# A change to a kernel

A Trainium2 kernel in raw Bass. Each change is traced through the code before it is run; then its result is given, and at the end why.

## The inputs

From the reference program:

~~~python
kernel_name = 'mk_adaln_d1_jaxref_r8_c929d4'
~~~

The reference program's inputs, by name, type and shape:

~~~text
L0_attn_x: float32 [16, 256, 128]
L0_attn_ln1_w: float32 [128]
L0_attn_Wq: float32 [128, 128]
L0_attn_Wk: float32 [128, 128]
L0_attn_Wv: float32 [128, 128]
L0_attn_rel_bias: float32 [32, 16]
L0_attn_scale: float32 [16]
L0_attn_Wo: float32 [128, 128]
L0_attn_ln2_w: float32 [128]
L0_attn_W1: float32 [128, 512]
L0_attn_W2: float32 [512, 128]
L0_ffn_gate_w: float32 [32, 128]
L0_ffn_w1: float32 [32, 128, 96]
L0_ffn_w3: float32 [32, 128, 96]
L0_ffn_w2: float32 [32, 96, 128]
L0_ffn_e_bias: float32 [32]
L0_c: float32 [16, 128]
L0_wmod: float32 [128, 768]
~~~

## The kernel

This version passes the check below. Parts that the changes do not touch are left out, as marked.

~~~python
from contextlib import ExitStack
import numpy as np
import concourse.bass as bass
from concourse import mybir
ALU = mybir.AluOpType
ACT = mybir.ActivationFunctionType
F32 = mybir.dt.float32
BF16 = mybir.dt.bfloat16
I32 = mybir.dt.int32
U32 = mybir.dt.uint32
AX_X = mybir.AxisListType.X
RMAX = bass.bass_isa.ReduceOp.max
P = 128
NB, SEQ, D = 16, 256, 128
TPB = SEQ // P
NT = NB * TPB
H, HD = 16, 8
HID = 512
NBUCKET, MAXDIST = 32, 128
NE, TOPK, INNER = 32, 4, 96
LN_EPS, RMS_EPS, KQ_EPS = 1e-5, 1e-6, 1e-6
MASKED = -1e30
SAFE = 80.0
RL = 3 * P
UNITS = H // 2
HW = SEQ + P
UW = 2 * HW
QH = 4
DW = 144
YROWS = NT * P * TOPK
REGION = NB * SEQ + P
DUMMY = NE * REGION
XTILES = NT * TOPK + NE
XG = 4
XSTEPS = XTILES // XG
GROUP = 4
NPAIR = NB // 2
S_A, S_B = 0, 2
PRE, CTX = 4, 6
def bucket_one_hot():
    out = np.zeros((NBUCKET, RL), np.float32)
    exact = NBUCKET // 2
    for d in range(1, SEQ):
        if d < exact:
            n = d
        else:
            big = np.log(np.float32(d) / np.float32(exact)) / np.float32(np.log(MAXDIST / exact))
            n = min(exact + int(np.float32(big * np.float32(NBUCKET - exact))), NBUCKET - 1)
        out[n, d + P - 1] = 1.0
    return out
def build(nc, x, ln1_w, Wq, Wk, Wv, rel_bias, scale, Wo, ln2_w, W1, W2, gate_w, w1, w3, w2, e_bias, c, wmod,
          onehot, out):
    ctx = ExitStack()
    with ctx:
        def sb(name, shape, dt=F32):
            return ctx.enter_context(nc.sbuf_tensor(name, shape, dt))
        def sem(name):
            return ctx.enter_context(nc.semaphore(name))
        def dram(name, shape):
            return nc.dram_tensor(name, shape, F32, kind="Internal").ap()
        mod_rows = dram("mod_rows", (NB, 6 * D))
        dist_row = dram("dist_row", (H, RL))
        dist_rep = dram("dist_rep", (H, P, RL))
        xs = dram("xs", (DUMMY + P, DW))
        ys = dram("ys", (YROWS, D))
        ident = sb("ident", [P, P])
        identb = sb("identb", [P, P], BF16)
        tri = sb("tri", [P, P], BF16)
        rest = sb("rest", [P, P], BF16)
        onesb = sb("onesb", [P, P], BF16)
        ones = sb("ones", [P, 1])
        iota_e = sb("iota_e", [P, NE])
        tile_no = sb("tile_no", [P, 2])
        wqkv = sb("wqkv", [P, 3 * D])
        wo = sb("wo", [P, D])
        w1s = sb("w1s", [P, HID])
        w2s = sb("w2s", [P, HID // P, D])
        ln1 = sb("ln1", [P, 1])
        ln2 = sb("ln2", [P, 1])
        gate = sb("gate", [NE, D])
        gateT = sb("gateT", [P, NE])
        ebias = sb("ebias", [P, NE])
        scol = sb("scol", [H, 1])
# ... lines 84 to 94 left out
        X = sb("X", [P, NT, D])
        Y = sb("Y", [P, NT, D])
        BIAS = sb("BIAS", [P, UNITS, UW])
# ... lines 98 to 106 left out
        XH = sb("XH", [P, TPB, D])
        hT = [sb(f"hT{i}", [P, SEQ]) for i in range(2)]
        HB = [sb(f"HB{i}", [P, TPB, D]) for i in range(2)]
        ssq = [sb(f"ssq{i}", [P, TPB]) for i in range(2)]
        hsq = sb("hsq", [P, TPB, D])
        QKN = sb("QKN", [P, 2 * TPB * P])
        QKR = sb("QKR", [P, 2 * TPB * P])
        sq = QKR
        RAW = [sb(f"RAW{i}", [P, TPB, 3 * D]) for i in range(2)]
        head_of = sb("head_of", [P, H])
        hmask = sb("hmask", [P, QH])
        QKT = sb("QKT", [P, GROUP * TPB * TOPK * DW])
        QM = [QKT[:, i * (QH + 1) * SEQ:i * (QH + 1) * SEQ + QH * SEQ].rearrange("p (j t) -> p j t", j=QH)
              for i in range(2)]
        KT = [QKT[:, i * (QH + 1) * SEQ + QH * SEQ:(i + 1) * (QH + 1) * SEQ] for i in range(2)]
        V = [sb(f"V{i}", [P, TPB, H, 32]) for i in range(2)]
        NARG = 2 * TPB * H + TPB
# ... lines 124 to 128 left out
        L = [sb(f"L{i}", [P, UW]) for i in range(2)]
        LM = sb("LM", [P, UW])
        PR = [sb(f"PR{i}", [P, UW]) for i in range(4)]
        YT = sb("YT", [P, H // 4, SEQ])
        rden = sb("rden", [P, TPB, H])
        YN = sb("YN", [P, TPB, D])
        YNT = sb("YNT", [P, SEQ])
        mT = [YT[:, 2 * i, :] for i in range(2)]
        YS = [YT[:, 2 * i + 1, :].rearrange("p (t d) -> p t d", t=TPB) for i in range(2)]
# ... lines 138 to 145 left out
        ROWS = [f.rearrange("p (t k w) -> p t k w", t=TPB, k=TOPK) for f in h2_flat]
# ... lines 147 to 153 left out
        OH = [sb(f"OH{i}", [P, TPB, TOPK, NE], BF16) for i in range(2)]
        OHT = sb("OHT", [P, TPB, TOPK, NE])
# ... lines 156 to 162 left out
        var_g = sb("var_g", [P, GROUP * TPB])
        tg = [sb(f"tg{i}", [P, GROUP * TPB]) for i in range(3)]
        place_no = sb("place_no", [P, NT * TOPK])
        pad_no = sb("pad_no", [P, 1])
        cnt = sb("cnt", [P, NE])
        cnti = sb("cnti", [P, NE], I32)
        ntile = sb("ntile", [P, NE])
        tend = sb("tend", [P, NE])
        onesf = sb("onesf", [P, NE])
        ge = sb("ge", [P, 2, NE])
        ge2 = sb("ge2", [P, 2, NE])
        tv = sb("tv", [P, 4])
        treg = sb("treg", [1, 4, P], I32)
        pad_row = sb("pad_row", [P, DW])
        over = sb("over", [P, NE])
        last_at = sb("last_at", [P, 2, NE])
        skip = sb("skip", [P, 2])
        twice = sb("twice", [P, 2 * P])
        xg = [PR[i][:, 0:XG * DW].rearrange("p (j w) -> p j w", w=DW) for i in range(4)]
        xgT = [V[1][:, i, :, :].rearrange("p h s -> p (h s)") for i in range(2)]
        sg = [L[i][:, 0:XG * INNER] for i in range(2)]
        aa = [QKN[:, 0:XG * INNER], QKR[:, 0:XG * INNER]]
        aT = [hid[1][:, 0:2, :].rearrange("p a b -> p (a b)"), YT[:, 2:4, :].rearrange("p a b -> p (a b)")]
        yo = [hid[1][:, 2:4, :].rearrange("p a b -> p (a b)"), YT[:, 0:2, :].rearrange("p a b -> p (a b)")]
        yidx = [sb(f"yidx{i}", [P, XG], I32) for i in range(2)]
        tag = [sb(f"tag{i}", [P, XG, 2]) for i in range(4)]
        G = [f[:, i * TPB * TOPK * D:(i + 1) * TPB * TOPK * D].rearrange("p (t k d) -> p t k d", t=TPB, k=TOPK)
             for f, n in ((w13, 6), (w2r[:, :, :].rearrange("p e d -> p (e d)"), 4)) for i in range(n)]
        acc = [V[0][:, :, :, :].rearrange("p t h s -> p (t h s)")[:, i * SEQ:(i + 1) * SEQ].rearrange(
            "p (t d) -> p t d", t=TPB) for i in range(4)]
        def summed_on_pe(b):
            return b % 3 != 2
        PS = ctx.enter_context(nc.psum_tensor("PS", [P, 8, 512], F32))
        names = """ld_c ld_wm ident_ready ld_x0 ld_x ld_w ld_v ld_b ld_e pool_c pool_s pool_n
            sc_act sc_dve sc_pe md_pe md_dve wr_mod ld_moda0 ld_moda ld_mod gt_pe gt_dve dr_pe dr_dve wr_dist
            rep_dist0 rep_dist1 rep_dist2 rep_dist3 ld_bias0 ld_bias1 ld_bias2 ld_bias3 bias0
            dve_s flag_ready hm_ready
# ... lines 200 to 204 left out
            m_s h_s rt_s rg_s h2_free h2_ready r_t r_tev r_lg r_th r_mask r_rank ln_ready xn_ready  pos_ready
             cnt_pe zero_ready zero_done  x_rows0 x_rows1 x_rows2 x_rows3  tv_pe tv_ready t_ready tw_pe tw_ready
            xt_pe xt_ev gu_pe sg_act a_dve at_pe at_act y_pe y_ev yst0 yst1 settled
             acc_s sum_s acc_ready ost0 ost1 ost2 ost3 ks_pe scat0 scat1 h2_copies""".split()
        names += [f"g_rows{i}" for i in range(len(G))] + [f"g_free{i}" for i in range(len(G))]
        s = {n: sem(n) for n in names}
        block = ctx.enter_context(nc.Block())
        def at(b, *batches):
            return isinstance(b, int) and b in batches
        def bank(b, n=512, m=0):
            return PS[:, b, m:m + n]
        def pair_of(b, n):
            return [(b, n), (b + 1, n + 1)]
        def all_turns(eng, turn):
            pairs = [pair_of(2 * k, 2 * (k % 2)) for k in range(NPAIR)] + [[]]
            turn(pairs[0], [], pairs[1], 0)
            turn(pairs[1], pairs[0], pairs[2], 1)
            turn(pairs[2], pairs[1], pairs[3], 2)
            with eng.Fori(0, NPAIR // 2 - 2) as four:
                b = four * 4
                turn(pair_of(b + 6, 2), pair_of(b + 4, 0), pair_of(b + 8, 0), four * 2 + 3)
                turn(pair_of(b + 8, 0), pair_of(b + 6, 2), pair_of(b + 10, 2), four * 2 + 4)
            turn(pairs[-2], pairs[-3], [], NPAIR - 1)
            turn([], pairs[-2], [], NPAIR)
        def settle(eng):
            eng.sem_inc(s["settled"], 1)
        class Steps:
            def __init__(self, eng, name, start=0, alone=False):
                self.eng, self.sem, self.n, self.at, self.alone = eng, s[name], start, 0, alone
            def __call__(self, ins):
                ins.then_inc(self.sem, 1)
                self.n += 1
                return ins
            def wait(self):
                self.eng.wait_ge(self.sem, self.at + self.n)
                if self.alone:
                    settle(self.eng)
        def rsqrt(eng, step, y, a, t1, t2, fused=True):
            step(eng.tensor_scalar(y.bitcast(I32), a.bitcast(I32), -0.5, float(0x5f3759df), ALU.mult, ALU.add))
            for _ in range(3):
                step.wait()
# ... lines 246 to 258 left out
        def mean_var(dve, step, n=NT, mean=mean, var=var, tmp=rstd, st1=st1, st2=st2):
            step.wait()
            step(dve.tensor_tensor(st1[:, 0:n], stats[:, 0:n, 1], stats[:, 0:n, 4], ALU.add))
            step(dve.tensor_tensor(st2[:, 0:n], stats[:, 0:n, 1], stats[:, 0:n, 4], ALU.subtract))
            step(dve.tensor_tensor(tmp[:, 0:n], stats[:, 0:n, 2], stats[:, 0:n, 5], ALU.add))
            step.wait()
            step(dve.tensor_scalar(mean[:, 0:n], st1[:, 0:n], 0.5, None, ALU.mult))
            step(dve.scalar_tensor_tensor(st2[:, 0:n], st2[:, 0:n], 0.25, st2[:, 0:n], ALU.mult, ALU.mult))
            step.wait()
            step(dve.scalar_tensor_tensor(var[:, 0:n], tmp[:, 0:n], 1.0 / D, st2[:, 0:n], ALU.mult, ALU.add))
        def load_many(engine, table, at, top, n=8):
            return nc.values_load_multi_w_load_instructions(
                table[:, bass.ds(at, n)], engines=[engine], min_val=0, max_val=top,
                skip_runtime_bounds_check_because="every entry is clamped where the table is made")[1]
        def row_stats(dve, step, src):
            for n in range(NT):
                last = dve.bn_stats(stats[:, n, :], src[:, n, :])
            step(last)
        def tok(buf, b, t=0, n=1):
            return buf[:, bass.ds(b * TPB + t, n), :]
        def tok1(buf, b, t):
            return tok(buf, b, t).rearrange("p a d -> p (a d)")
        @block.sync
        def _(sp):
# ... lines 283 to 297 left out
            def rows_of_mod(first, n):
                return bass.AP(mod_rows.tensor, first * 6 * D, [[0, P], [6 * D, n], [1, 2 * D]])
            sp.dma_start(moda[:, 0:4, :, :].rearrange("p b m d -> p b (m d)"), rows_of_mod(0, 4)).then_inc(s["ld_moda0"], 16)
            sp.wait_ge(s["wr_dist"], 16)
            def replicate(j):
                sp.dma_start(dist_rep[j::QH, :, :].rearrange("h p l -> p h l"),
                             bass.AP(dist_row.tensor, j * RL, [[0, P], [QH * RL, QH], [1, RL]])
                             ).then_inc(s[f"rep_dist{j}"], 16)
            def skew(j):
                sp.wait_ge(s[f"rep_dist{j}"], 16)
                heads = BIAS[:, 2 * j:2 * j + 2, :].rearrange("p u (i w) -> p (u i) w", w=HW)
                for first, w in ((0, SEQ), (SEQ, P)):
                    src = bass.AP(dist_rep.tensor, j * P * RL + P, [[RL - 1, P], [QH * P * RL, QH], [1, w]])
                    sp.dma_start(heads[:, :, first:first + w], src).then_inc(s[f"ld_bias{j}"], 16)
            replicate(0)
# ... lines 313 to 328 left out
            sp.wait_ge(s["zero_ready"], 1)
            sp.dma_start(bass.AP(xs.tensor, 0, [[DW, P], [REGION * DW, NE + 1], [1, DW]]),
                         pad_row[:, :].unsqueeze(1).to_broadcast([P, NE + 1, DW])).then_inc(s["zero_done"], 16)
            sp.wait_ge(s["h_ready"], NB)
            sp.dma_start(modb[:, :, :, :].rearrange("p b m d -> p b (m d)"),
                         bass.AP(mod_rows.tensor, 2 * D, [[0, P], [6 * D, NB], [1, 4 * D]])).then_inc(s["ld_mod"], 16)
            sp.wait_ge(s["l_ready"], NB * UNITS + 2)
            w13v = w13.rearrange("p (e g i) -> p e g i", e=NE, g=2)
# ... lines 337 to 340 left out
            def rows_at(i):
                return load_many(mybir.EngineType.SP, rows_of, i * XG, DUMMY)
            def load_pair(rows, buf):
                for j in range(2 * XG):
                    sp.dma_start(xg[buf + j // XG][:, j % XG, :],
                                 xs[bass.ds(rows[j], P), :]).then_inc(s[f"x_rows{buf + j // XG}"], 16)
            first, second = rows_at(0), rows_at(2)
            sp.wait_ge(s["scat0"], 16 * NT * TOPK // 2)
# ... lines 349 to 351 left out
            with sp.Fori(0, XSTEPS // 4 - 1) as four:
                i = four * 4
                for pair in range(2):
                    rows = rows_at(i + 2 * pair + 4)
                    sp.wait_ge(s["xt_ev"], i + 2 * pair + 2 + 2)
                    load_pair(rows, 2 * pair)
            for par in range(2):
                sp.wait_ge(s[f"yst{par}"], 16 * XG * XSTEPS // 2)
            ysv = ys[0:YROWS, :].rearrange("(b p t k) d -> b p (t k d)", b=NB, t=TPB, p=P)
            for b in range(NB):
                r = b % len(G)
# ... lines 363 to 366 left out
        def _(pool):
# ... lines 368 to 370 left out
            st(pool.memset(tri[:, :], 1.0))
            st(pool.memset(rest[:, :], 1.0))
            st.wait()
            for m in (ident, identb):
                last = pool.affine_select(out=m[:, :], in_=m[:, :], compare_op=ALU.not_equal, fill=1.0, base=0,
                                          pattern=[[-1, P]], channel_multiplier=1)
            last.then_inc(s["ident_ready"], 1)
            pool.affine_select(out=tri[:, :], in_=tri[:, :], compare_op=ALU.is_ge, fill=0.0, base=-1,
                               pattern=[[1, P]], channel_multiplier=-1)
            pool.affine_select(out=rest[:, :], in_=rest[:, :], compare_op=ALU.is_ge, fill=0.0, base=0,
                               pattern=[[-1, P]], channel_multiplier=1)
            pool.memset(onesb[:, :], 1.0)
            pool.memset(ones[:, :], 1.0)
            pool.memset(onesf[:, :], 1.0)
            pool.iota(iota_e[:, :], [[1, NE]], base=0, channel_multiplier=0, allow_small_or_imprecise_dtypes=True)
            pool.iota(tile_no[:, :], [[P, 2]], base=0, channel_multiplier=1, allow_small_or_imprecise_dtypes=True)
            pool.iota(place_no[:, :], [[P * TPB * TOPK, NB], [1, TPB * TOPK]], base=0, channel_multiplier=TPB * TOPK,
                      allow_small_or_imprecise_dtypes=True)
            pool.iota(pad_no[:, :], [[0, 1]], base=YROWS, channel_multiplier=1, allow_small_or_imprecise_dtypes=True)
            pool.memset(QKT[:, :], 0.0)
            pool.memset(V[0][:, :, :, :], 0.0)
            pool.memset(pad_row[:, :], 0.0)
            st(pool.memset(V[1][:, :, :, :], 0.0))
            st.wait()
            pool.tensor_copy(pad_row[:, D + 1:D + 2], pad_no[:, :]).then_inc(s["zero_ready"], 1)
            for v in V:
                last = pool.memset(v[:, :, :, HD:HD + 1], 1.0)
            last.then_inc(s["pool_c"], 1)
            nqk = 2 * TPB * H
            STEPS_N = 15
            def scale_h(b, par):
                pool.wait_ge(s["xh_ready"], b + 1)
                settle(pool)
                pool.tensor_tensor(HB[par][:, :, :], XH[:, :, :], moda[:, bass.ds(b, 1), 1, :].to_broadcast([P, TPB, D]),
                                   ALU.mult).then_inc(s["h_scaled"], 1)
            def shift_h(b, par):
                pool.wait_ge(s["h_scaled"], b + 1)
                settle(pool)
                pool.tensor_tensor(HB[par][:, :, :], HB[par][:, :, :],
                                   moda[:, bass.ds(b, 1), 0, :].to_broadcast([P, TPB, D]), ALU.add).then_inc(s["h_ready"], 1)
            def keep_h(b, par):
                pool.wait_ge(s["h_ready"], b + 1)
                settle(pool)
                pool.tensor_copy(tok(Y, b, 0, TPB), HB[par][:, :, :]).then_inc(s["h_kept"], 1)
            def h_rows(b, par):
                if b >= 2:
                    pool.wait_ge(s["hT_ready"], b - 1)
                    settle(pool)
                scale_h(b, par)
                shift_h(b, par)
                keep_h(b, par)
            def squares(b, par):
                pool.wait_ge(s["raw_done"], b + 1)
                settle(pool)
                qk = RAW[par][:, :, 0:2 * D].rearrange("p t (q d) -> p t q d", q=2)
                pool.tensor_tensor(sq[:, :].rearrange("p (q t d) -> p t q d", q=2, t=TPB), qk, qk,
                                   ALU.mult).then_inc(s["sq_done"], 1)
            def norms(b, hb=None, par=None):
                step = Steps(pool, "pool_n", alone=True)
                step.at = (b - 1) * STEPS_N
                pool.wait_ge(s["ss_ready"], b + 1)
# ... lines 432 to 437 left out
                step.wait()
                step(pool.tensor_scalar(rs[:, :].bitcast(I32), arg[:, :].bitcast(I32), -0.5, float(0x5f3759df),
                                        ALU.mult, ALU.add))
                for i in range(3):
# ... lines 442 to 458 left out
            def values(b, par):
                pool.wait_ge(s["rs_done"], b + 1)
                if not at(b, 0):
                    pool.wait_ge(s["pv_done"], (b - 1) * 4 + 2)
                settle(pool)
                for t in range(TPB):
                    last = pool.tensor_scalar(V[par][:, t, :, 0:HD].rearrange("p (g c) d -> p c g d", c=QH),
                                              RAW[par][:, t, 2 * D:3 * D].rearrange("p (c g d) -> p c g d", c=QH, g=QH),
                                              rs[:, nqk + t:nqk + t + 1], None, ALU.mult)
                last.then_inc(s["v_ready"], 1)
            def row_max(b, units):
                with pool.If(big == 1):
                    for u in units:
                        pool.wait_ge(s["g_in"], b * UNITS + u + 1)
                        settle(pool)
                        pool.partition_all_reduce(LM[:, :], L[u % 2][:, :], P, RMAX).then_inc(s["g_max"], 1)
# ... lines 475 to 508 left out
            for left in range(4, -1, -1):
                sequence(NB - 1 - left, left % 2 ^ 1, left)
            def scatter(g, first=False):
                for j in range(GROUP):
                    b = g * GROUP + j
# ... lines 514 to 516 left out
                    for t in range(TPB):
                        for k in range(TOPK):
                            pool.indirect_dma_start(
                                out=xs, out_offset=bass.IndirectOffsetOnAxis(
                                    ap=posi[j][:, t * TOPK + k:t * TOPK + k + 1], axis=0),
                                in_=ROWS[j][:, t, k, :], in_offset=None).then_inc(s[f"scat{j % 2}"], 16)
                    if not first or j > 0:
                        pool.wait_ge(s[f"scat{(j + 1) % 2}"], (g * GROUP + j + 1) // 2 * (TPB * TOPK * 16))
                        pool.sem_inc(s["h2_free"], 1)
            pool.wait_ge(s["zero_done"], 16)
            pool.sem_inc(s["h2_free"], GROUP)
            scatter(0, first=True)
            with pool.Fori(1, NB // GROUP) as g:
                scatter(g)
            def y_rows(i, par):
                pool.wait_ge(s["y_ev"], i + 1 + 2)
                settle(pool)
                for j in range(XG):
                    pool.indirect_dma_start(
                        out=ys, out_offset=bass.IndirectOffsetOnAxis(ap=yidx[par][:, j:j + 1], axis=0),
                        in_=yo[par][:, j * P:(j + 1) * P], in_offset=None, bounds_check=YROWS - 1,
                        oob_is_err=False).then_inc(s[f"yst{par}"], 16)
            with pool.Fori(0, XSTEPS // 2) as two:
                y_rows(two * 2, 0)
                y_rows(two * 2 + 1, 1)
        @block.scalar
        def _(act):
            xv = x.rearrange("b (t p) d -> p (b t) d", p=P)
            act.dma_start(X[:, 0:8, :], xv[:, 0:8, :]).then_inc(s["ld_x0"], 16)
            act.sem_inc(s["exp_done"], 2)
            act.wait_ge(s["ld_c"], 16)
            act.activation(cth[:, :], csb[:, :], ACT.Tanh, scale=0.5).then_inc(s["sc_act"], 1)
            for i in range(1, 4):
                act.dma_start(X[:, i * 8:(i + 1) * 8, :], xv[:, i * 8:(i + 1) * 8, :]).then_inc(s["ld_x"], 16)
            def make_hT(b, par):
                act.wait_ge(s["xt_done"], b + 1)
                if not at(b, 0, 1):
                    act.wait_ge(s["qkv_done"], b - 1)
                act.activation(hT[par][:, :], bank(CTX, SEQ), ACT.Copy)
                for t in range(TPB):
                    last = act.activation(hsq[:, t, :], HB[par][:, t, :], ACT.Square, accum_out=ssq[par][:, t:t + 1])
                last.then_inc(s["hT_ready"], 1)
            def raw(b, par):
                act.wait_ge(s["qkv_done"], b + 1)
                act.activation(RAW[par][:, :, :], PS[:, PRE:PRE + TPB, 0:3 * D], ACT.Copy).then_inc(s["raw_done"], 1)
            def qk_heads(b, par):
                act.wait_ge(s["qkt_done"], 2 * b + 1)
                act.activation(KT[par], bank(PRE, SEQ, SEQ), ACT.Copy)
                for j in range(2):
                    last = act.activation(QM[par][:, j, 0:SEQ - 1], bank(PRE, SEQ - 1, 1), ACT.Identity,
                                          scale=hmask[:, j:j + 1])
                last.then_inc(s["qkt_act"], 1)
            def exp(b, u):
                act.wait_ge(s["l_ready"], b * UNITS + u + 1 + 2)
                if u % 2 == 0:
                    act.wait_ge(s["pv_done"], b * 4 + u // 2 + 1)
                act.activation(PR[u % 4][:, :], L[u % 2][:, :], ACT.Exp).then_inc(s["exp_done"], 1)
            def context(b, half):
                act.wait_ge(s["pv_done"], b * 4 + 2 * half + 2 + 2)
                if half == 0 and not at(b, 0):
                    act.wait_ge(s["o2_done"], b)
                v = bank(CTX + half).rearrange("p (g t) -> p g t", t=SEQ)
                act.activation(YT[:, 2 * half:2 * half + 2, 1:SEQ], v[:, :, 0:SEQ - 1], ACT.Copy)
                act.activation(YT[:, 2 * half:2 * half + 2, 0:1], v[:, :, SEQ - 1:SEQ], ACT.Copy
                               ).then_inc(s["yt_ready"], 1)
            def yn_T(b):
                act.wait_ge(s["o4_done"], b + 1)
                act.activation(YNT[:, :], bank(CTX + 1, SEQ), ACT.Copy).then_inc(s["ynt_ready"], 1)
            def sequence(b, par, first=False, left=NB):
                exp(b, 0)
                exp(b, 1)
# ... lines 588 to 612 left out
            qk_heads(0, 0)
            sequence(0, 0, first=True)
            with act.Fori(0, 5) as two:
                b = two * 2 + 1
# ... lines 617 to 622 left out
            def stage(b, n):
                act.wait_ge(s["y_ready"], b + 1)
                if not at(b, 0, 1):
                    act.wait_ge(s["z_done"], b)
                act.activation(YS[n % 2], tok(Y, b, 0, TPB), ACT.Copy).then_inc(s["ys_staged"], 1)
            def m_evac(b, n):
                act.wait_ge(s["m_t"], b + 1)
                act.activation(mT[n % 2], bank(0, SEQ), ACT.Copy).then_inc(s["m_tev"], 1)
            def relu(b, n):
                act.wait_ge(s["m_hid"], b + 1)
                act.activation(hid[n % 2][:, :, :].rearrange("p (a c) t -> p a (c t)", a=2), PS[:, 1:3, :],
                               ACT.Relu).then_inc(s["relu_act"], 1)
            def normal(b, n, k):
                act.wait_ge(s["ln_ready"], k + 1)
                act.wait_ge(s["h2_free"], b + 1)
                for t in range(TPB):
                    c_ = (n % 2) * TPB + t
                    last = act.activation(H2[n][:, t, :], tok1(X, b, t), ACT.Identity, bias=nmr_g[:, c_:c_ + 1],
                                          scale=rstd_g[:, c_:c_ + 1])
                last.then_inc(s["xn_ready"], 1)
            def routed(b, n):
                act.wait_ge(s["r_t"], b + 1)
                act.activation(H2T[n % 2], bank(4, SEQ), ACT.Copy).then_inc(s["r_tev"], 1)
                act.wait_ge(s["r_lg"], b + 1)
                act.activation(th[n % 2][:, :, :].rearrange("p t e -> p (t e)"), bank(5, TPB * NE),
                               ACT.Tanh, scale=0.5).then_inc(s["r_th"], 1)
                act.activation(ROWS[n][:, :, 1:TOPK, 0:D], H2[n].unsqueeze(2).to_broadcast([P, TPB, TOPK - 1, D]),
                               ACT.Copy)
                act.activation(ROWS[n][:, :, :, D + 1], place_no[:, bass.ds(b * TPB * TOPK, TPB * TOPK)]
                               .rearrange("p (t k) -> p t k", t=TPB), ACT.Copy).then_inc(s["h2_copies"], 1)
# ... lines 653 to 672 left out
            def silu(i, par):
                act.wait_ge(s["gu_pe"], i + 1)
                act.wait_ge(s["a_dve"], i + 1)
                act.activation(sg[par].rearrange("p (a b i) -> p a b i", a=2, b=2),
                               PS[:, 2 + 2 * par:4 + 2 * par, 0:4 * INNER]
                               .rearrange("p a (b g i) -> p a b g i", b=2, g=2)[:, :, :, 0, :],
                               ACT.Silu).then_inc(s["sg_act"], 1)
            def a_T(i, par):
                act.wait_ge(s["at_pe"], i + 1)
                act.wait_ge(s["y_pe"], i + 1)
                act.activation(aT[par][0:INNER, :], PS[0:INNER, 2 + 2 * par, :], ACT.Copy).then_inc(s["at_act"], 1)
            act.sem_inc(s["at_act"], 2)
            def step(i, par, left=XSTEPS):
                if left >= 1:
                    silu(i + 1, 1 - par)
                a_T(i, par)
# ... lines 689 to 701 left out
        def _(pe):
# ... lines 703 to 708 left out
            pe.matmul(PS[0:NB, 2, :], scT[:, :], wm[:, 0:4 * D], start=True, stop=True)
            pe.matmul(PS[0:NB, 1, 0:2 * D], scT[:, :], wm[:, 4 * D:6 * D], start=True, stop=True).then_inc(s["md_pe"], 1)
            pe.wait_ge(s["ld_b"], 64)
            pe.matmul(PS[0:H, 3, 0:RL], relb[:, :], oneh[:, :], start=True, stop=True).then_inc(s["dr_pe"], 1)
            pe.wait_ge(s["ld_w"], 16 * 5)
            pe.transpose(bank(4, NE), gate[:, :], ident[0:NE, 0:NE]).then_inc(s["gt_pe"], 1)
            pe.wait_ge(s["gt_dve"], 1)
            def h_T(b, par):
                pe.wait_ge(s["h_ready"], b + 1)
                if not at(b, 0):
                    pe.wait_ge(s["hT_ready"], b)
                if not at(b, 0, 1, 2):
                    pe.wait_ge(s["yt_ready"], 2 * (b - 3) + 1)
                for t in range(TPB):
                    last = pe.transpose(bank(CTX, P, t * P), HB[par][:, t, :], ident[:, :])
                last.then_inc(s["xt_done"], 1)
            def qkv(b, par):
                pe.wait_ge(s["hT_ready"], b + 1)
                if at(b, 1):
                    pe.wait_ge(s["raw_done"], 1)
                elif not at(b, 0):
                    pe.wait_ge(s["qkt_act"], b - 1)
                    pe.wait_ge(s["qkt_dve"], b - 1)
                for t in range(TPB):
                    last = pe.matmul(bank(PRE + t, 3 * D), hT[par][:, t * P:(t + 1) * P], wqkv[:, :], start=True, stop=True)
                last.then_inc(s["qkv_done"], 1)
            def qk_T(b, raws):
                pe.wait_ge(s["qn_done"], b + 1)
                pe.wait_ge(s["raw_done"], raws)
                for qk in range(2):
                    for t in range(TPB):
                        last = pe.transpose(bank(PRE, P, qk * SEQ + t * P), QKN[:, (qk * TPB + t) * P:(qk * TPB + t + 1) * P],
                                            ident[:, :])
                last.then_inc(s["qkt_done"], 1)
                for t in range(TPB):
                    last = pe.transpose(bank(PRE + 1, P, t * P), QKN[:, t * P:(t + 1) * P], ident[:, :])
                last.then_inc(s["qkt_done"], 1)
# ... lines 746 to 782 left out
            def ctx_T(b, heads=None):
                pe.wait_ge(s["yt_ready"], 2 * b + 2)
                if heads is not None:
                    pe.wait_ge(s["qkt_act"], heads)
                    pe.wait_ge(s["qkt_dve"], heads)
                for t in range(TPB):
                    for g in range(H // 4):
                        last = pe.transpose(bank(PRE + t, P, g * P), YT[:, g, t * P:(t + 1) * P], ident[:, :])
                last.then_inc(s["o2_done"], 1)
            def yn_T(b):
                pe.wait_ge(s["o3_done"], b + 1)
                for t in range(TPB):
                    last = pe.transpose(bank(CTX + 1, P, t * P), YN[:, t, :], ident[:, :])
                last.then_inc(s["o4_done"], 1)
            def y_out(b):
                pe.wait_ge(s["ynt_ready"], b + 1)
                for t in range(TPB):
                    last = pe.matmul(bank(CTX + 1, P, SEQ + t * P), YNT[:, t * P:(t + 1) * P], wo[:, :], start=True, stop=True)
                last.then_inc(s["o5_done"], 1)
            def sequence(b, par, first=False, left=NB):
                if not first:
                    products(b - 1, 1 - par, 3)
# ... lines 805 to 830 left out
            pair(0, 0, 0)
            sequence(0, 0, first=True)
            pe.wait_ge(s["ld_v"], 16 * 9)
            with pe.Fori(0, 5) as two:
# ... lines 835 to 845 left out
            def m_transposes(b, n):
                pe.wait_ge(s["ys_staged"], b + 1)
                for t in range(TPB):
                    last = pe.transpose(bank(0, P, t * P), YS[n % 2][:, t, :], ident[:, :])
                last.then_inc(s["m_t"], 1)
            def hidden(b, n):
                pe.wait_ge(s["m_tev"], b + 1)
                for ch in range(HID // P):
                    last = pe.matmul(bank(1 + ch // 2, SEQ, (ch % 2) * SEQ), w1s[:, ch * P:(ch + 1) * P],
                                     mT[n % 2], start=True, stop=True)
                last.then_inc(s["m_hid"], 1)
            def mlp_out(b, n):
                pe.wait_ge(s["relu_act"], b + 1)
                pe.wait_ge(s["z_done"], b + 1)
                for t in range(TPB):
                    for ch in range(HID // P):
                        last = pe.matmul(bank(3, P, t * P), hid[n % 2][:, ch, t * P:(t + 1) * P], w2s[:, ch, :],
                                         start=(ch == 0), stop=(ch == HID // P - 1))
                last.then_inc(s["m_z"], 1)
            def logits(b, n):
                pe.wait_ge(s["h2_ready"], b + 1)
                for t in range(TPB):
                    last = pe.transpose(bank(4, P, t * P), H2[n][:, t, :], ident[:, :])
                last.then_inc(s["r_t"], 1)
                pe.wait_ge(s["r_tev"], b + 1)
                for t in range(TPB):
                    last = pe.matmul(bank(5, NE, t * NE), H2T[n % 2][:, t * P:(t + 1) * P], gateT[:, :],
                                     start=True, stop=True)
                last.then_inc(s["r_lg"], 1)
            def count(at, left, right, start=False):
                for k in range(TOPK):
                    last = pe.matmul(bank(6, NE, at * NE), left[:, :], right[:, k, :], start=start and k == 0, stop=True,
                                     skip_group_check=True)
                return last
            def all_before(n):
                count(0, rest, OH[n % 2][:, 0, :, :])
                return count(0, onesb, OH[n % 2][:, 1, :, :])
            def ranks(b, n):
                pe.wait_ge(s["r_mask"], b + 1)
                if not at(b, 0):
                    all_before(n + 1)
                    count(1, rest, OH[(n + 1) % 2][:, 1, :, :])
                count(0, tri, OH[n % 2][:, 0, :, :], start=at(b, 0))
                count(1, onesb, OH[n % 2][:, 0, :, :])
                count(1, tri, OH[n % 2][:, 1, :, :]).then_inc(s["r_rank"], 1)
# ... lines 891 to 910 left out
            hidden(0, 0)
            all_turns(pe, turn)
            pe.wait_ge(s["pos_ready"], NB)
            all_before(NB - 1).then_inc(s["cnt_pe"], 1)
            pe.wait_ge(s["tv_ready"], 1)
            for j in range(4):
                last = pe.matmul(PS[0:1, 1, j * P:(j + 1) * P], tv[:, j:j + 1], ident[:, :], start=True, stop=True)
            last.then_inc(s["tv_pe"], 1)
            for j in range(2):
                last = pe.matmul(bank(0, P, j * P), skip[:, j:j + 1].to_broadcast([P, P]), ident[:, :], start=True, stop=True)
            last.then_inc(s["tw_pe"], 1)
            pe.wait_ge(s["t_ready"], 1)
            pe.wait_ge(s["tw_ready"], 1)
            pe.wait_ge(s["ld_e"], 32)
            e_of = treg[0:1, 0:2, :].rearrange("p a b -> p (a b)")
            w2f = w2e[:, :, :].rearrange("i e d -> i (e d)")
            def rows_T(i, buf, turn):
                pe.wait_ge(s[f"x_rows{buf}"], 16 * XG * (turn + 1))
                pe.wait_ge(s["xt_ev"], i + 1)
                for j in range(XG):
                    last = pe.transpose(bank(buf % 2, P, j * P), xg[buf][:, j, 0:P], ident[:, :])
                last.then_inc(s["xt_pe"], 1)
            def gate_up(i, par, experts):
                pe.wait_ge(s["xt_ev"], i + 1 + 2)
                pe.wait_ge(s["a_dve"], i + 1)
                pe.wait_ge(s["at_act"], i + 1)
                settle(pe)
                for j, e in enumerate(experts):
                    last = pe.matmul(bank(2 + 2 * par + j // 2, 2 * INNER, (j % 2) * 2 * INNER),
                                     xgT[par][:, j * P:(j + 1) * P], w13[:, bass.ds(e * (2 * INNER), 2 * INNER)],
                                     start=True, stop=True)
                last.then_inc(s["gu_pe"], 1)
            def a_T(i, par):
                pe.wait_ge(s["a_dve"], i + 1 + 2)
                for j in range(XG):
                    last = pe.transpose(PS[0:INNER, 2 + 2 * par, j * P:(j + 1) * P], aa[par][:, j * INNER:(j + 1) * INNER],
                                        ident[:, :])
                last.then_inc(s["at_pe"], 1)
            def down(i, par, experts):
                pe.wait_ge(s["at_act"], i + 1 + 2)
                pe.wait_ge(s["y_ev"], i + 1)
                settle(pe)
                for j, e in enumerate(experts):
                    last = pe.matmul(bank(6 + par, P, j * P), aT[par][0:INNER, j * P:(j + 1) * P], w2f[:, bass.ds(e * D, D)],
                                     start=True, stop=True)
                last.then_inc(s["y_pe"], 1)
            pe.sem_inc(s["y_pe"], 2)
            def experts(i, n):
                return load_many(mybir.EngineType.PE, e_of, i * XG, NE - 1, n * XG)
            def eight_steps(i, turn, now=None, ahead=None, left=XSTEPS):
                first = now is not None
# ... lines 962 to 987 left out
            down(XSTEPS - 1, 1, experts(XSTEPS - 1, 1))
            pe.wait_ge(s["xt_ev"], XSTEPS + 2)
            pe.wait_ge(s["y_ev"], XSTEPS + 2)
            n = 0
# ... lines 992 to 1005 left out
        def _(dve):
            st = Steps(dve, "dve_s")
            dve.sem_inc(s["l_ready"], 2)
            dve.sem_inc(s["z_done"], 1)
            dve.sem_inc(s["xt_ev"], 2)
            dve.sem_inc(s["a_dve"], 2)
            dve.sem_inc(s["y_ev"], 2)
            def layer_stats(first, n):
                for i in range(first, first + n):
                    last = dve.bn_stats(stats[:, i, :], X[:, i, :])
                st(last)
# ... lines 1017 to 1033 left out
            def x_hat(b):
                if not at(b, 0):
                    dve.wait_ge(s["h_scaled"], b)
                for t in range(TPB):
                    last = dve.tensor_scalar(XH[:, t, :], tok1(X, b, t), mean[:, bass.ds(b * TPB + t, 1)],
                                              rstd[:, bass.ds(b * TPB + t, 1)], ALU.subtract, ALU.mult)
                last.then_inc(s["xh_ready"], 1)
            def sums(b, par):
                dve.wait_ge(s["sq_done"], b + 1)
                dve.tensor_reduce(nt1[:, 0:nqk], sq[:, :].rearrange("p (n d) -> p n d", d=HD), AX_X, ALU.add)
                dve.tensor_scalar(arg[:, nqk:], ssq[par][:, :], 1.0 / D, RMS_EPS, ALU.mult, ALU.add
                                  ).then_inc(s["ss_ready"], 1)
            def normalize_qk(b, par):
                dve.wait_ge(s["rs_done"], b + 1)
                for t in range(TPB):
                    last = dve.tensor_tensor(
                        QKN[:, :].rearrange("p (q t h d) -> p q t h d", q=2, t=TPB, h=H)[:, :, t, :, :],
                        RAW[par][:, t, 0:2 * D].rearrange("p (q h d) -> p q h d", q=2, h=H),
                        rs[:, 0:nqk].rearrange("p (q t h) -> p q t h", q=2, t=TPB)[:, :, t, :].unsqueeze(3)
                        .to_broadcast([P, 2, H, HD]), ALU.mult)
                last.then_inc(s["qn_done"], 1)
            def q_heads(b, par):
                dve.wait_ge(s["qkt_done"], 2 * b + 2)
                dve.tensor_tensor(QM[par][:, 2:QH, 0:SEQ - 1],
                                  bank(PRE + 1, SEQ - 1, 1).unsqueeze(1).to_broadcast([P, QH - 2, SEQ - 1]),
                                  hmask[:, 2:QH].unsqueeze(2).to_broadcast([P, QH - 2, SEQ - 1]), ALU.mult
                                  ).then_inc(s["qkt_dve"], 1)
# ... lines 1061 to 1065 left out
                def plus_bias():
                    return dve.tensor_tensor(L[u % 2][:, :].rearrange("p (j w) -> p j w", j=2), PS[:, at:at + 2, 0:HW],
                                             BIAS[:, u, :].rearrange("p (j w) -> p j w", j=2), ALU.add)
# ... lines 1069 to 1079 left out
            def normalize(b):
                dve.wait_ge(s["o2_done"], b + 1)
                v = PS[:, PRE:PRE + TPB, :].rearrange("p t (h s) -> p t h s", s=32)
                dve.reciprocal(rden[:, :, :], v[:, :, :, HD]).then_inc(s["c_s"], 1)
                dve.wait_ge(s["c_s"], b + 1)
                dve.tensor_tensor(YN[:, :, :].rearrange("p t (h d) -> p t h d", d=HD), v[:, :, :, 0:HD],
                                  rden[:, :, :].unsqueeze(3).to_broadcast([P, TPB, H, HD]), ALU.mult).then_inc(s["o3_done"], 1)
            def y_rows(b):
                dve.wait_ge(s["o5_done"], b + 1)
                dve.wait_ge(s["h_kept"], b + 1)
                dve.tensor_tensor(tok(Y, b, 0, TPB), bank(CTX + 1, SEQ, SEQ).rearrange("p (t d) -> p t d", t=TPB),
                                  tok(Y, b, 0, TPB), ALU.add).then_inc(s["y_ready"], 1)
                dve.wait_ge(s["y_ready"], b + 1)
                for t in range(TPB):
                    last = dve.bn_stats(stats[:, bass.ds(b * TPB + t, 1), :].rearrange("p a s -> p (a s)"), tok1(Y, b, t))
                if at(b, NB - 1):
                    st(last)
            def zero_bias(j):
                dve.wait_ge(s[f"ld_bias{j}"], 32)
                dve.memset(BIAS[:, 2 * j:2 * j + 2, :].rearrange("p u (i w) -> p u i w", w=P)[:, :, 1:6:3, P - 1], 0.0)
                dve.memset(BIAS[:, 2 * j:2 * j + 2, :].rearrange("p u (i w) -> p u i w", w=P)[:, :, 2:6:3, P - 1], 0.0
                           ).then_inc(s["bias0"], 1)
                dve.wait_ge(s["bias0"], j + 1)
            def sequence(b, par, first=False, left=NB):
                if first:
                    zero_bias(0)
# ... lines 1106 to 1231 left out
            STEPS_M, STEPS_R, STEPS_G = 4, 11, 17
# ... lines 1233 to 1251 left out
            def group_stats(g, n):
                step = Steps(dve, "rg_s")
                step.at = g * STEPS_G
                mean_var(dve, step, n, mean_g, var_g, tg[0], tg[1], tg[2])
                step.wait()
                step(dve.tensor_scalar(var_g[:, 0:n], var_g[:, 0:n], LN_EPS, None, ALU.add))
                step.wait()
                rsqrt(dve, step, rstd_g[:, 0:n], var_g[:, 0:n], tg[1][:, 0:n], tg[2][:, 0:n])
                step.wait()
                dve.scalar_tensor_tensor(nmr_g[:, 0:n], mean_g[:, 0:n], -1.0, rstd_g[:, 0:n], ALU.mult, ALU.mult
                                         ).then_inc(s["ln_ready"], 1)
                assert step.n == STEPS_G, step.n
            def modulated(b, n):
                step = Steps(dve, "h_s")
                step.at = b
                dve.wait_ge(s["xn_ready"], b + 1)
                step(dve.tensor_tensor(H2[n], H2[n], modb[:, bass.ds(b, 1), 2, :].to_broadcast([P, TPB, D]), ALU.mult))
                step.wait()
                dve.tensor_tensor(H2[n], H2[n], modb[:, bass.ds(b, 1), 1, :].to_broadcast([P, TPB, D]),
                                  ALU.add).then_inc(s["h2_ready"], 1)
# ... lines 1272 to 1311 left out
            def place(b, j):
# ... lines 1313 to 1320 left out
                step.wait()
                dve.scalar_tensor_tensor(posi[j][:, :], ids, float(REGION), rk[:, :], ALU.mult, ALU.add
                                         ).then_inc(s["pos_ready"], 1)
                assert step.n == STEPS_R, step.n
# ... lines 1325 to 1345 left out
            st.wait()
            st(dve.tensor_scalar(over[:, :], cnt[:, :], -float(P), 0.0, ALU.add, ALU.max))
            st(dve.tensor_scalar(cnti[:, :], cnt[:, :], float(P - 1), None, ALU.add))
            st.wait()
            st(dve.tensor_scalar(cnti[:, :], cnti[:, :], 7, None, ALU.logical_shift_right))
# ... lines 1351 to 1355 left out
            for j in range(2):
                last = dve.tensor_scalar(ge[:, j, :], tend[:, :], tile_no[:, j:j + 1], None, ALU.is_le)
            st(last)
            st.wait()
# ... lines 1360 to 1362 left out
            st(dve.tensor_reduce(tv[:, 2:4], ge2[:, :, :], AX_X, ALU.add))
            st(dve.tensor_scalar(nt1[:, 0:2], tv[:, 0:2], NE - 0.5, float(P), ALU.is_lt, ALU.mult))
            for j in range(2):
                last = dve.scalar_tensor_tensor(last_at[:, j, :], iota_e[:, :], tv[:, j:j + 1], over[:, :],
                                                ALU.is_equal, ALU.mult)
            st(last)
            st.wait()
            st(dve.tensor_tensor(nt2[:, 0:2], tile_no[:, :], tv[:, 2:4], ALU.subtract))
            st(dve.tensor_reduce(rk[:, 0:2], last_at[:, :, :], AX_X, ALU.add))
            st.wait()
            st(dve.tensor_tensor(wsum[:, :], nt2[:, 0:2], nt1[:, 0:2], ALU.mult))
            st.wait()
            st(dve.tensor_tensor(nt2[:, 0:2], wsum[:, :], rk[:, 0:2], ALU.min))
            st.wait()
            dve.tensor_tensor(skip[:, :], wsum[:, :], nt2[:, 0:2], ALU.subtract)
            st(dve.scalar_tensor_tensor(tv[:, 2:4], tv[:, 0:2], float(REGION), nt2[:, 0:2], ALU.mult, ALU.add))
            st.wait()
            dve.tensor_scalar(tv[:, 0:2], tv[:, 0:2], float(NE - 1), None, ALU.min).then_inc(s["tv_ready"], 1)
            dve.wait_ge(s["tv_pe"], 1)
            dve.tensor_copy(treg[:, :, :].rearrange("p a b -> p (a b)"), PS[0:1, 1, :]).then_inc(s["t_ready"], 1)
            dve.wait_ge(s["tw_pe"], 1)
            dve.tensor_scalar(twice[:, :], bank(0, 2 * P), tile_no[:, 0:1], float(2 * YROWS), ALU.is_gt, ALU.mult
                              ).then_inc(s["tw_ready"], 1)
            dve.wait_ge(s["tw_ready"], 1)
            def rows_ev(i, par, buf, first=False):
                dve.wait_ge(s["xt_pe"], i + 1)
                if not first:
                    dve.wait_ge(s["y_ev"], i - 4 + 1 + 2)
                dve.tensor_copy(tag[buf][:, :, :], xg[buf][:, :, D:D + 2])
                dve.tensor_copy(xgT[par], bank(par)).then_inc(s["xt_ev"], 1)
            def act_mul(i, par):
                dve.wait_ge(s["sg_act"], i + 1)
                dve.tensor_tensor(aa[par].rearrange("p (a b i) -> p a b i", a=2, b=2),
                                  sg[par].rearrange("p (a b i) -> p a b i", a=2, b=2),
                                  PS[:, 2 + 2 * par:4 + 2 * par, 0:4 * INNER]
                                  .rearrange("p a (b g i) -> p a b g i", b=2, g=2)[:, :, :, 1, :],
                                  ALU.mult).then_inc(s["a_dve"], 1)
            def y_evac(i, par, buf, turns=None):
                dve.wait_ge(s["y_pe"], i + 1 + 2)
                if turns is not None:
                    dve.wait_ge(s[f"yst{par}"], turns * (16 * XG))
                dve.tensor_tensor(yo[par].rearrange("p (j d) -> p j d", j=XG),
                                  bank(6 + par).rearrange("p (j d) -> p j d", j=XG),
                                  tag[buf][:, :, 0:1].to_broadcast([P, XG, D]), ALU.mult)
                dve.tensor_tensor(yidx[par][:, :], tag[buf][:, :, 1], twice[:, bass.ds(i * XG, XG)], ALU.max
                                  ).then_inc(s["y_ev"], 1)
            def step(i, n, turns, left=XSTEPS):
                if left >= 1:
                    act_mul(i + 1, (n + 1) % 2)
                if left >= 2:
                    rows_ev(i + 2, n % 2, (n + 2) % 4, first=at(i, 0, 1))
                if not at(i, 0):
                    y_evac(i - 1, (n + 1) % 2, (n + 3) % 4, None if at(i, 1, 2) else turns)
            for i in range(2):
                rows_ev(i, i, i, first=True)
            act_mul(0, 0)
            for i in range(4):
# ... lines 1420 to 1449 left out
NAMES = ["x", "ln1_w", "Wq", "Wk", "Wv", "rel_bias", "scale", "Wo", "ln2_w", "W1", "W2", "gate_w", "w1", "w3", "w2",
         "e_bias", "c", "wmod"]
def kernel(L0_attn_x, L0_attn_ln1_w, L0_attn_Wq, L0_attn_Wk, L0_attn_Wv, L0_attn_rel_bias, L0_attn_scale,
# ... lines 1453 to 1456 left out
    values = [L0_attn_x, L0_attn_ln1_w, L0_attn_Wq, L0_attn_Wk, L0_attn_Wv, L0_attn_rel_bias, L0_attn_scale,
              L0_attn_Wo, L0_attn_ln2_w, L0_attn_W1, L0_attn_W2, L0_ffn_gate_w, L0_ffn_w1, L0_ffn_w3, L0_ffn_w2,
              L0_ffn_e_bias, L0_c, L0_wmod, bucket_one_hot()]
    nc = bacc.Bacc("TRN2", target_bir_lowering=False, num_devices=1)
    arrays, args = {}, []
    for name, value in zip(NAMES + ["onehot"], values):
        a = np.ascontiguousarray(value)
        arrays[f"in_{name}"] = a
        args.append(nc.dram_tensor(f"in_{name}", a.shape, mybir.dt.from_np(a.dtype), kind="ExternalInput").ap())
    out = nc.dram_tensor("out", (NB, SEQ, D), F32, kind="ExternalOutput").ap()
# ... lines 1467 to 1470 left out
~~~

## The check

Each version is built for the chip and then run in the instruction-level simulator with its race detector on. The run must end, and the outputs must be finite and agree with the reference within bounds. A version can fail by a data race, a semaphore race, a deadlock, NaN or inf, wrong values, a read of memory that it has not written, or a refusal by the build. The simulator fills memory that was never written with NaN and refuses most reads of bytes that still belong to an earlier tile. The race detector takes semaphore waits and drains, with what follows from them, as order. Queue order serves between TensorE's matmuls and transposes, except in the row-tile case below; on another engine it does not order a compute instruction's write after an earlier compute instruction's read, whatever the distance. It also counts as data races, when nothing orders them, two engines on one PSUM bank and 32-partition quadrant, reads included; two matmuls from different row tiles of one tiling mode into one bank and quadrant; and two Pool instructions in which different Q7 cores both read or both write the same 16 partitions, the cores being counted from each operand's start partition. A wait on an engine's compute instruction covers its earlier compute instructions. Most reads of SBUF or PSUM bytes last written under another tensor's name are refused, padding included.

## Change 1, to the kernel above

~~~diff
--- before.py
+++ after.py
@@ -62,7 +62,7 @@
         dist_row = dram("dist_row", (H, RL))
         dist_rep = dram("dist_rep", (H, P, RL))
         xs = dram("xs", (DUMMY + P, DW))
-        ys = dram("ys", (YROWS, D))
+        ys = dram("ys", (YROWS + 2 * P * P, D))
         ident = sb("ident", [P, P])
         identb = sb("identb", [P, P], BF16)
         tri = sb("tri", [P, P], BF16)
@@ -178,6 +178,7 @@
         last_at = sb("last_at", [P, 2, NE])
         skip = sb("skip", [P, 2])
         twice = sb("twice", [P, 2 * P])
+        slot_no = sb("slot_no", [P, 2 * P])
         xg = [PR[i][:, 0:XG * DW].rearrange("p (j w) -> p j w", w=DW) for i in range(4)]
         xgT = [V[1][:, i, :, :].rearrange("p h s -> p (h s)") for i in range(2)]
         sg = [L[i][:, 0:XG * INNER] for i in range(2)]
@@ -386,7 +387,8 @@
             pool.iota(tile_no[:, :], [[P, 2]], base=0, channel_multiplier=1, allow_small_or_imprecise_dtypes=True)
             pool.iota(place_no[:, :], [[P * TPB * TOPK, NB], [1, TPB * TOPK]], base=0, channel_multiplier=TPB * TOPK,
                       allow_small_or_imprecise_dtypes=True)
-            pool.iota(pad_no[:, :], [[0, 1]], base=YROWS, channel_multiplier=1, allow_small_or_imprecise_dtypes=True)
+            pool.iota(pad_no[:, :], [[0, 1]], base=4 * YROWS, channel_multiplier=0, allow_small_or_imprecise_dtypes=True)
+            pool.iota(slot_no[:, :], [[P, 2 * P]], base=YROWS, channel_multiplier=1, allow_small_or_imprecise_dtypes=True)
             pool.memset(QKT[:, :], 0.0)
             pool.memset(V[0][:, :, :, :], 0.0)
             pool.memset(pad_row[:, :], 0.0)
@@ -534,8 +536,7 @@
                 for j in range(XG):
                     pool.indirect_dma_start(
                         out=ys, out_offset=bass.IndirectOffsetOnAxis(ap=yidx[par][:, j:j + 1], axis=0),
-                        in_=yo[par][:, j * P:(j + 1) * P], in_offset=None, bounds_check=YROWS - 1,
-                        oob_is_err=False).then_inc(s[f"yst{par}"], 16)
+                        in_=yo[par][:, j * P:(j + 1) * P], in_offset=None).then_inc(s[f"yst{par}"], 16)
             with pool.Fori(0, XSTEPS // 2) as two:
                 y_rows(two * 2, 0)
                 y_rows(two * 2 + 1, 1)
@@ -926,13 +927,11 @@
             w2f = w2e[:, :, :].rearrange("i e d -> i (e d)")
             def rows_T(i, buf, turn):
                 pe.wait_ge(s[f"x_rows{buf}"], 16 * XG * (turn + 1))
-                pe.wait_ge(s["xt_ev"], i + 1)
                 for j in range(XG):
                     last = pe.transpose(bank(buf % 2, P, j * P), xg[buf][:, j, 0:P], ident[:, :])
                 last.then_inc(s["xt_pe"], 1)
             def gate_up(i, par, experts):
                 pe.wait_ge(s["xt_ev"], i + 1 + 2)
-                pe.wait_ge(s["a_dve"], i + 1)
                 pe.wait_ge(s["at_act"], i + 1)
                 settle(pe)
                 for j, e in enumerate(experts):
@@ -1381,14 +1380,16 @@
             dve.wait_ge(s["tv_pe"], 1)
             dve.tensor_copy(treg[:, :, :].rearrange("p a b -> p (a b)"), PS[0:1, 1, :]).then_inc(s["t_ready"], 1)
             dve.wait_ge(s["tw_pe"], 1)
-            dve.tensor_scalar(twice[:, :], bank(0, 2 * P), tile_no[:, 0:1], float(2 * YROWS), ALU.is_gt, ALU.mult
-                              ).then_inc(s["tw_ready"], 1)
+            st(dve.tensor_scalar(twice[:, :], bank(0, 2 * P), tile_no[:, 0:1], None, ALU.is_gt))
+            st.wait()
+            dve.tensor_tensor(twice[:, :], twice[:, :], slot_no[:, :], ALU.mult).then_inc(s["tw_ready"], 1)
             dve.wait_ge(s["tw_ready"], 1)
             def rows_ev(i, par, buf, first=False):
                 dve.wait_ge(s["xt_pe"], i + 1)
                 if not first:
                     dve.wait_ge(s["y_ev"], i - 4 + 1 + 2)
-                dve.tensor_copy(tag[buf][:, :, :], xg[buf][:, :, D:D + 2])
+                dve.tensor_copy(tag[buf][:, :, 0], xg[buf][:, :, D])
+                dve.tensor_tensor(tag[buf][:, :, 1], xg[buf][:, :, D + 1], slot_no[:, bass.ds(i * XG, XG)], ALU.min)
                 dve.tensor_copy(xgT[par], bank(par)).then_inc(s["xt_ev"], 1)
             def act_mul(i, par):
                 dve.wait_ge(s["sg_act"], i + 1)
~~~

### Trace

**Step 1. The hunks.**
- `ys` grows from `YROWS` to `YROWS + 2 * P * P` rows.
- A new SBUF tensor `slot_no` [P, 256] fp32 takes 1 KiB per partition.
- `pad_no` becomes the constant `4 * YROWS` on all partitions, and a new Pool `iota` fills `slot_no`.
- `y_rows` loses `bounds_check` and `oob_is_err`. It indexes `ys` by `yidx` and still increments `yst{par}` by 16.
- `rows_T` loses its wait on `xt_ev` (PSUM banks 0 and 1).
- `gate_up` loses its wait on `a_dve` (banks 2 to 5).
- `twice` becomes a compare followed by a product with `slot_no`, with one extra `dve_s` increment.
- `rows_ev` splits the tag copy into a copy of column D and a `min` of column D+1 with `slot_no`.

**Step 2. Index ranges.** `YROWS` is 32·128·4 = 16384. `slot_no[p, c]` is 16384 + 128c + p with c up to 255, so its maximum is 16384 + 32640 + 127 = 49151. `ys` has 16384 + 32768 = 49152 rows, so the largest slot is the last row. All these values are exact in fp32. `XTILES` is 160 and `XSTEPS` is 40, so `bass.ds(i * XG, XG)` ends at column 160 of 256 when i = 39.

**Step 3. Can an index leave `ys`, now that no bounds check drops it?**
- Real row: column D+1 holds `place_no`, below 16384. The `min` keeps it, and `max` with a `twice` of 0 keeps it.
- Padding row: it holds 65536, and `min` gives its slot. `twice` is 0 or the same slot, so the slot stands.
- Repeated row of a tile moved back: the compare gives 1, `twice` is the slot, and `max` replaces the place by the slot.

All three lie in 0..49151.

**Step 4. Do two rows write one address?** A slot is unique in (tile, partition), because partitions stride by 1 and tiles by 128. A real place is written only by its unskipped tile, as before. The Trainium skill's DMA page warns that destination indices must be unique within one DMA, and here they are unique across DMAs too. `ysv` reads `ys[0:YROWS, :]` after both `yst` waits, and the slot rows are never read. The question closes on the arithmetic.

**Step 5. Who writes `slot_no`, and when?** The Pool `iota` precedes `last.then_inc(s["pool_c"], 1)` and all of `norms`. DVE passes `dve.wait_ge(s["rs_done"], b + 1)` in `normalize_qk`, long before the routing tail. `rs_done` belongs to the normalization chain, whose lines are partly left out, but its readers show it following Pool's set-up. Pool's own later outputs, such as `h_kept`, are also awaited by DVE in `y_rows`, and `keep_h` is printed on Pool. A wait on an engine's compute instruction covers its earlier compute instructions, so `slot_no` is complete. `pad_no` is read by Pool after `st.wait()` on the later `memset` of `V[1]`, which covers its `iota`.

**Step 6. The `twice` pair.** The first instruction reads bank 0 in PSUM with a pointer scalar in SBUF, and now has a single operation, the form `ge` already has. `st(...)` increments `dve_s`, and `st.wait()` orders the read after the write. The product has two SBUF inputs that both start at partition 0, and it runs in place element by element. `tw_ready` moves to the product, so PE's `pe.wait_ge(s["tw_ready"], 1)` also covers the earlier read of bank 0. DVE waits for `tw_ready` itself before later reads. Whether left-out lines reuse `st` is not shown; the counter object would carry the new count anyway.

**Step 7. The tag split.** The copy takes [P, 4] from `xg[..., D]`. The `min` takes [P, 4] from `xg[..., D+1]` and [P, 4] from `slot_no`. Both write columns of a [P, 4, 2] tensor, all fp32 in SBUF.
- Overwriting: the retained `y_ev` wait orders these writes after the `y_evac` of four steps before.
- Reading: `y_evac(i)` waits for `y_pe`, which follows `down(i)`. That follows PE's `gate_up(i)`, which waited for `xt_ev`. The `xt_ev` increment comes after both tag writes.
- SP reloads `xg` only after `xt_ev`, which covers both reads.

The first trip has i = 0 and columns 0..3, a middle trip i = 20 has 80..83, and the last has 156..159.

**Step 8. The removed `a_dve` wait.** `gate_up(i)` overwrites banks that `act_mul(i-2)` read. The old condition `a_dve >= i+1`, with 2 preset, means `act_mul(0..i-2)` have finished. The kept `at_act >= i+1`, also preset to 2, means ACT's `a_T(i-2)` has finished. That one waited for `at_pe >= i-1`, hence for PE's `a_T(i-2)`, which waited for `a_dve >= (i-2)+1+2 = i+1`. The same value is reached. For i = 0 and 1 both presets satisfy it; for i = 2 `at_act >= 3` needs ACT's `a_T(0)`, and so `a_dve >= 3`. `silu(i-2)` also precedes ACT's `a_T(i-2)`. The order closes.

**Step 9. The removed `xt_ev` wait.** `rows_T(m)` writes bank m%2, which `rows_ev(m-2)` read on DVE. Does `x_rows` supply this? SP loads steps m and m+1 together after `xt_ev >= m`, that is, after `rows_ev(0..m-3)`. That is one step short for m, and two short for m+1. So `x_rows` does not suffice.

The other source is PE's own queue: `gate_up(m-2)` waits for `xt_ev >= m+1`, so `rows_ev(m-2)` is done. If it stands before `rows_T(m)`, the order holds. The call order lies in `eight_steps`, which is partly left out. The printed DVE order is `rows_ev(0)`, `rows_ev(1)`, `act_mul(0)`, then in step i `act_mul(i+1)`, `rows_ev(i+2)`. The ACT order is `silu(i+1)`, `a_T(i)`. A PE that matches these issues `gate_up(i)` before step i, where `rows_T(i+2)` is first needed. For m = 2 that is `gate_up(0)` with `xt_ev >= 3`; for m = 39 it is `gate_up(37)` with `xt_ev >= 40`. A PE that issues `rows_T(m)` before `gate_up(m-2)` would break this, but nothing printed points to it.

**Step 10. Banks 0 and 1 at the start.** `rows_T(0)` and `rows_T(1)` follow the `t_ready` and `tw_ready` waits, so DVE's reads of banks 1 and 0 are over.

**Step 11. Space.** The SBUF growth is 1 KiB per partition. The total cannot be formed, because several tensors are left out.

**Step 12. Weighing.** No fault is certain. The riskiest new access is `rows_T(m)` writing bank m%2 against the `rows_ev` read of step m-2. The line that closes it is `pe.wait_ge(s["xt_ev"], i + 1 + 2)` in `gate_up`, given the call order the other engines imply. The residual risks are that hidden order, as a PSUM data race, and then space. The forecast is a pass.

Verdict before the run: it passes the check (chance of passing: 84 in 100).

### Result

The version passed the check. It also gave the right result on a Trainium2 chip.

## Why change 1 passed

A near version failed with a data race:

~~~text
RaceCondition: Single-core race (core 0)
WRITE(ys) without proper synchronization with prior op WRITE(ys) that updates yst1 to 16, but this WRITE only waited on yst1 >= 0. Both are SDMA packets (numbered per (queue, engine) ring, over the whole run, in the order their producers registered them): prior is packet #132 on SWDGE queue 0 (qPoolDynamic) engine 0; current is packet #136 on SWDGE queue 0 (qPoolDynamic) engine 0: same ring (engine 0), but no packet from #132 up to (not including) #136 carries DMB or WB, and a bit on the later packet itself orders nothing before it. Remedy: DMB or WB on the earlier packet (or one between them) [cut]
[cut]
~~~

From that version to this one:

~~~diff
--- before.py
+++ after.py
@@ -63,5 +63,5 @@
         dist_rep = dram("dist_rep", (H, P, RL))
         xs = dram("xs", (DUMMY + P, DW))
-        ys = dram("ys", (YROWS + P, D))
+        ys = dram("ys", (YROWS + 2 * P * P, D))
         ident = sb("ident", [P, P])
         identb = sb("identb", [P, P], BF16)
@@ -179,4 +179,5 @@
         skip = sb("skip", [P, 2])
         twice = sb("twice", [P, 2 * P])
+        slot_no = sb("slot_no", [P, 2 * P])
         xg = [PR[i][:, 0:XG * DW].rearrange("p (j w) -> p j w", w=DW) for i in range(4)]
         xgT = [V[1][:, i, :, :].rearrange("p h s -> p (h s)") for i in range(2)]
@@ -387,5 +388,6 @@
             pool.iota(place_no[:, :], [[P * TPB * TOPK, NB], [1, TPB * TOPK]], base=0, channel_multiplier=TPB * TOPK,
                       allow_small_or_imprecise_dtypes=True)
-            pool.iota(pad_no[:, :], [[0, 1]], base=YROWS, channel_multiplier=1, allow_small_or_imprecise_dtypes=True)
+            pool.iota(pad_no[:, :], [[0, 1]], base=4 * YROWS, channel_multiplier=0, allow_small_or_imprecise_dtypes=True)
+            pool.iota(slot_no[:, :], [[P, 2 * P]], base=YROWS, channel_multiplier=1, allow_small_or_imprecise_dtypes=True)
             pool.memset(QKT[:, :], 0.0)
             pool.memset(V[0][:, :, :, :], 0.0)
@@ -1379,6 +1381,7 @@
             dve.tensor_copy(treg[:, :, :].rearrange("p a b -> p (a b)"), PS[0:1, 1, :]).then_inc(s["t_ready"], 1)
             dve.wait_ge(s["tw_pe"], 1)
-            dve.tensor_scalar(twice[:, :], bank(0, 2 * P), tile_no[:, 0:1], pad_no[:, 0:1], ALU.is_gt, ALU.mult
-                              ).then_inc(s["tw_ready"], 1)
+            st(dve.tensor_scalar(twice[:, :], bank(0, 2 * P), tile_no[:, 0:1], None, ALU.is_gt))
+            st.wait()
+            dve.tensor_tensor(twice[:, :], twice[:, :], slot_no[:, :], ALU.mult).then_inc(s["tw_ready"], 1)
             dve.wait_ge(s["tw_ready"], 1)
             def rows_ev(i, par, buf, first=False):
@@ -1386,5 +1389,6 @@
                 if not first:
                     dve.wait_ge(s["y_ev"], i - 4 + 1 + 2)
-                dve.tensor_copy(tag[buf][:, :, :], xg[buf][:, :, D:D + 2])
+                dve.tensor_copy(tag[buf][:, :, 0], xg[buf][:, :, D])
+                dve.tensor_tensor(tag[buf][:, :, 1], xg[buf][:, :, D + 1], slot_no[:, bass.ds(i * XG, XG)], ALU.min)
                 dve.tensor_copy(xgT[par], bank(par)).then_inc(s["xt_ev"], 1)
             def act_mul(i, par):
~~~

The likeliest break is two `ys` scatters naming one row. `y_rows` issues its four `indirect_dma_start` calls with no wait between them, and this version has dropped `bounds_check=YROWS - 1`. In the passing kernel that check, with `oob_is_err=False`, discarded the padding and repeated rows.

In the near version `pad_no` was `YROWS` plus the partition, so discarded rows of different tiles in one partition aimed at the same row. Its message, WRITE(ys) after WRITE(ys) with `yst1 >= 0`, fits that. The prior write takes `yst1` to 16, so it is the first scatter of step 1. The 128 scatters to `xs` and the four of step 0 make 132, so at one packet per scatter on a ring the current write, #136, is probably the first scatter of step 2, whose `y_rows` waits on `y_ev` and not on `yst1`. Its ring note says that sharing engine 0's ring does not order them. The Trainium skill's DMA page also says that two DMAs through one engine are not ordered.

Here `slot_no` is 16384 + 128·column + partition, distinct for each tile and partition. `ALU.min` against the 65536 in a padding row yields that slot. `twice` times `slot_no`, followed by `ALU.max`, yields it for a repeated row. Real places stay below 16384. The largest slot is 49151, and `ys` has 49152 rows. No two scatters therefore need an order, which follows from the code.

The removed `a_dve` wait is implied by the retained `at_act` wait. The removed `xt_ev` wait in `rows_T` depends on call order in `eight_steps`, which is partly left out.

The trace in hindsight. The forecast was right. Steps 2 to 4 decided it: bounded indices and a slot unique per tile and partition, the second of which the near version lacked. 

Recounted: the largest slot is 16384 + 32640 + 127 = 49151. In step 8, `at_act >= i+1` leads back to `a_dve >= i+1`. In step 9, SP's wait covers `rows_ev` only up to m-3, while `gate_up(m-2)` waits for `xt_ev >= m+1`.

Step 9 inferred PE's order from the DVE and ACT orders, because `eight_steps` is partly left out. The pass supports that order for the run, but prints no line of it. Step 5 leaned partly on `rs_done`, whose chain is partly left out; `h_kept`, set by the printed `keep_h`, closes it.

To carry over. When a bounds check that discarded scatter rows is removed, check that every row formerly discarded gets an in-range destination distinct from those of all scatters in flight, since sharing a queue or engine ring does not order their writes.
